# A change to a kernel

A Trainium2 kernel in raw Bass. Each change is traced through the code before it is run; then its result is given, and at the end why.

## The inputs

From the reference program:

~~~python
kernel_name = 'mk_perceiver_d1_seqx_r2_19bc0a'
~~~

The reference program's inputs, by name, type and shape:

~~~text
x: float32 [8, 64, 512]
ctx_1024: float32 [8, 1601, 512]
L0_xattn_Wq: float32 [512, 512]
L0_xattn_bq: float32 [512]
L0_xattn_Wk: float32 [512, 512]
L0_xattn_bk: float32 [512]
L0_xattn_Wv: float32 [512, 512]
L0_xattn_bv: float32 [512]
L0_xattn_Wo: float32 [512, 512]
L0_xattn_bo: float32 [512]
L0_attn_W_qkv: float32 [512, 1536]
L0_attn_b_qkv: float32 [1536]
L0_attn_W_out: float32 [512, 512]
L0_attn_b_out: float32 [512]
L0_ffn_w_gate: float32 [1408, 512]
L0_ffn_w_up: float32 [1408, 512]
L0_ffn_w_down: float32 [512, 1408]
~~~

## The kernel

This version passes the check below. Parts that the changes do not touch are left out, as marked.

~~~python
from contextlib import ExitStack
import numpy as np
import concourse.bass as bass
from concourse import mybir
F32 = mybir.dt.float32
F32R = mybir.dt.float32r
U32 = mybir.dt.uint32
ALU = mybir.AluOpType
ACT = mybir.ActivationFunctionType
AX_X = mybir.AxisListType.X
P = 128
BATCH, SEQ, D = 8, 64, 512
NT = BATCH * SEQ // P
NG = 2
KT = D // P
HEADS, DH = 16, 32
FREQ = SEQ // 2
TOPK = 4
FF = 1408
NFT = FF // P
QB = 16
CHUNKS = [(0, 512), (512, 512), (1024, 384)]
C_FWD, C_ID = 0, 128
C_EARLY = 256
C_CORR, C_DW, C_INVC, C_INVS, C_MASK, C_IND, C_IOTA, C_ONE, C_ROWS = 0, 256, 640, 896, 1152, 1156, 1158, 1222, 1224
NBIAS = 5
C_LATE = C_ROWS + NBIAS * P
TWO22 = float(2 ** 22)
GRID = 1.5 * TWO22
TOWARDS_ZERO = float(np.float32(1.0) - np.float32(2.0 ** -24))
def tables():
    t = np.arange(SEQ)
    f = np.arange(FREQ)
    ang = 2 * np.pi * np.outer(t, f) / SEQ
    alt = np.where(t % 2 == 0, 1.0, -1.0)
    cos, sin = np.cos(ang), np.sin(ang)
    sin_n = sin.copy()
    sin_n[:, 0] = alt
    early = np.zeros((P, C_EARLY))
    for b in range(2):
        r = slice(b * SEQ, (b + 1) * SEQ)
        early[r, C_FWD + b * FREQ:C_FWD + (b + 1) * FREQ] = cos / SEQ
        early[r, C_FWD + 64 + b * FREQ:C_FWD + 64 + (b + 1) * FREQ] = sin_n / SEQ
    early[:, C_ID:C_ID + P] = np.eye(P)
    late = np.zeros((P, C_LATE))
    scale = 64.0 * 2 / DH
    corr = np.zeros((4, FREQ, SEQ))
    corr[0] = scale * cos.T
    corr[1] = scale * cos.T
    corr[2] = scale * sin.T
    corr[3] = -scale * sin.T
    corr[0, 0] = scale / 2
    corr[1, 0] = scale / 2 * alt
    for i in range(4):
        late[:, C_CORR + i * 64:C_CORR + (i + 1) * 64] = np.tile(corr[i], (4, 1))
    cos_n = cos.copy()
    cos_n[:, 0] = alt
    for i, m in enumerate((cos, cos_n, sin)):
        late[:SEQ, C_DW + i * P:C_DW + (i + 1) * P] = np.tile(m, (1, 4))
    inv_c, inv_s = 2 * cos.T.copy(), 2 * sin.T.copy()
    inv_c[0], inv_s[0] = 1.0, alt
    for b in range(4):
        r = slice(b * FREQ, (b + 1) * FREQ)
        late[r, C_INVC + b * SEQ:C_INVC + (b + 1) * SEQ] = inv_c
        late[r, C_INVS + b * SEQ:C_INVS + (b + 1) * SEQ] = inv_s
        late[r, C_MASK + b] = 1.0
    late[:SEQ, C_IND] = 1.0
    late[SEQ:, C_IND + 1] = 1.0
    late[:, C_IOTA:C_IOTA + SEQ] = t
    late[:, C_ONE] = 1.0
    for i in range(3):
        late[i, C_ROWS + i * P:C_ROWS + (i + 1) * P:FREQ] = 1.0
    for i in range(3, NBIAS):
        late[i, C_ROWS + i * P:C_ROWS + (i + 1) * P] = 1.0
    return early.astype(np.float32), late.astype(np.float32)
NU = 2 * NFT + 4 * len(CHUNKS)
UX = 3
def unit_width(u):
    return CHUNKS[(u - 2 * NFT) % 3][1] if u >= 2 * NFT else D
def build_order():
    o = [("ctx_dft", 0), ("ln_a", 0), ("x_dft", 0), ("bias_rows", 0)]
    done = [0, 0, 0]
    def settle():
        if done[1] < done[0]:
            o.append(("u2", done[1]))
            done[1] += 1
    def quant(n):
        for _ in range(n):
            if done[0] - done[2] == UX and done[0] < NU:
                turn(1)
            if done[0] < NU:
                o.append(("u1", done[0]))
                done[0] += 1
            if done[0] > done[1] + 1 or (done[0] == NU and done[1] < NU):
                o.append(("u2", done[1]))
                done[1] += 1
    def turn(n):
        for _ in range(n):
            if done[2] < done[1]:
                o.append(("wt", done[2]))
                done[2] += 1
    o += [("k", 0), ("k", 1), ("k", 2), ("k", 3), ("q", 0), ("q", 1)]
    quant(2)
    o += [("prod", 0), ("prod", 1), ("spec", 0), ("q", 2)]
    quant(1)
    o += [("corr", 0), ("topk", 0), ("q", 3), ("prod", 2), ("prod", 3), ("spec", 1), ("v", 0), ("wT", 0)]
    quant(2)
    o += [("v", 1), ("ab", 0), ("corr", 1), ("topk", 1), ("v", 2), ("o", 0), ("wT", 1)]
    quant(2)
    turn(3)
    o += [("v", 3), ("ab", 1), ("ot", 0), ("ot", 1), ("o", 1)]
    quant(2)
    o += [("y", 0), ("y", 1), ("ot", 2), ("ot", 3), ("ln_b", 0), ("y", 2), ("y", 3)]
    quant(1)
    turn(3)
    o += [("xT", 0), ("xT", 1), ("ln_b", 1), ("kv", 0), ("kv", 1), ("kn", 0)]
    quant(3)
    o += [("qT", 0), ("qT", 1), ("xT", 2), ("xT", 3), ("kvT", 0), ("qn", 0), ("aT", 0), ("aT", 1)]
    quant(2)
    turn(4)
    o += [("kv", 2), ("kv", 3), ("kn", 1)]
    quant(3)
    o += [("z", 0), ("z", 1), ("qT", 2), ("qT", 3), ("kvT", 1), ("qn", 1), ("aT", 2), ("aT", 3)]
    o += [("ln_c", 0)]
    quant(1)
    o += [("z", 2), ("z", 3)]
    quant(22 - done[0] if done[0] < 22 else 0)
    quant(1)
    settle()
    turn(NU)
    o += [("qx1", 0), ("qx1", 1), ("qx2", 0), ("qx2", 1), ("xq", 0), ("xq", 1), ("ln_c", 1)]
    turn(NU)
    def gate_up(t, fill):
        for c in range(3):
            o.append(("gu", (t, c)))
            if c:
                o.append(("qh1", (t, c - 1)))
            if fill:
                quant(fill)
                settle()
                turn(fill)
            if c:
                o.append(("qh2", (t, c - 1)))
        o.append(("qh1", (t, 2)))
        o.append(("qh2", (t, 2)))
    def down(t):
        for c in range(3):
            o.append(("hT", (t, c)))
        o.append(("dn", t))
    gate_up(0, 2)
    o += [("qx1", 2), ("qx1", 3), ("qx2", 2), ("qx2", 3), ("xq", 2), ("xq", 3)]
    gate_up(1, 2)
    quant(NU)
    turn(NU)
    down(0)
    gate_up(2, 0)
    down(1)
    gate_up(3, 0)
    down(2)
    down(3)
    assert done == [NU] * 3, done
    first = [(s[:-1], i) for s, i in o if s in ("u1", "qx1", "qh1")]
    second = [(s[:-1], i) for s, i in o if s in ("u2", "qx2", "qh2")]
    for n, k in enumerate(first[:-3]):
        assert o.index((k[0] + "2", k[1])) < o.index((first[n + 3][0] + "1", first[n + 3][1])), k
    return o, first, second
def perceiver_layer(nc, x, ctx, Wq, bq, Wk, bk, Wv, bv, Wo, bo, W_qkv, b_qkv, W_out, b_out,
                    w_gate, w_up, w_down, early, late, out):
    order, first, second = build_order()
    job = {k: n for n, k in enumerate(first)}
    rounded = {k: n + 1 for n, k in enumerate(second)}
    NA = 3
    NS = 4
    RAW = 4
    stack = ExitStack()
    with stack:
        def sb(name, shape, dt=F32):
            return stack.enter_context(nc.sbuf_tensor(name, shape, dt))
        def sem(name):
            return stack.enter_context(nc.semaphore(name))
        x_sb = sb("x_sb", [P, NT, D])
        xb_sb = sb("xb_sb", [P, NT, D])
        ctx_v = sb("ctx_v", [P, NT, D])
        xn = sb("xn", [P, NT, D])
        xh = sb("xh", [P, KT, D])
        ch = sb("ch", [P, KT, D])
        kf = sb("kf", [P, NG, 2, D])
        of = kf
        oT = xh
        early_sb = sb("early_sb", [P, C_EARLY])
        late_sb = sb("late_sb", [P, C_LATE])
        wqkvA = sb("wqkvA", [P, 3, KT, D])
        wo_sb = sb("wo_sb", [P, KT, D])
        wB = sb("wB", [P, KT * 4 * D])
        wgu = sb("wgu", [P, 2, KT, FF])
        raw = sb("raw", [P, RAW, D])
        ux = sb("ux", [P, UX, D])
        va = sb("va", [P, NA, D])
        scl = sb("scl", [P, NS, D // QB])
        rcp = sb("rcp", [P, D // QB])
        amx = sb("amx", [P, D // QB])
# ... lines 202 to 205 left out
        rows = sb("rows", [NBIAS, NBIAS * P], F32R)
        bqc = sb("bqc", [P, KT])
# ... lines 208 to 229 left out
        pick = sb("pick", [64, TOPK, SEQ])
        wsh = sb("wsh", [64, SEQ])
        wshT = sb("wshT", [64, 64])
        gains = sb("gains", [P, 3, HEADS])
        prod = xn
        tmp_o = xn
        wq_sb, wk_sb, wv_sb = (wqkvA[:, i, :, :] for i in range(3))
        wd_sb = wqkvA[:, :, :, :].rearrange("p a k n -> p (a k n)")[:, 0:NFT * D].rearrange("p (j n) -> p j n", n=D)
        wqkv_sb = wB[:, 0:KT * 3 * D].rearrange("p (k n) -> p k n", k=KT)
        wout_sb = wB[:, KT * 3 * D:].rearrange("p (k n) -> p k n", k=KT)
        h_sb = wB[:, 0:2 * FF].rearrange("p (a n) -> p a n", a=2)
        hT_sb = wB[:, 2 * FF:4 * FF].rearrange("p (a j n) -> p a j n", a=2, n=P)
        silu = wB[:, 4 * FF:4 * FF + 2 * D].rearrange("p (a n) -> p a n", a=2)
        xT = xh[:, :, :].rearrange("p k (g n) -> p g k n", g=NG)
        sqT = ch[:, :, :].rearrange("p k (g n) -> p g k n", g=NG)
        aT = ctx_v[:, :, :].rearrange("p k (g n) -> p g k n", g=NG)
# ... lines 246 to 251 left out
        banks = [stack.enter_context(nc.psum_tensor(f"bank{i}", [P, 512], F32)) for i in range(8)]
        names = ["pe_ch", "pe_xh", "pe_k", "pe_q", "pe_corr", "pe_wT", "pe_ab", "pe_v", "pe_ot", "pe_y", "pe_xT",
# ... lines 254 to 260 left out
                 "dve_out", "dve_raw", "pool_xbo", "pool_xb1", "pool_w"]
        s = {n: sem(n) for n in names}
        ld = {n: sem("ld_" + n) for n in
              ["ctx0", "ctx1", "ctx2", "ctx3", "x0", "x1", "x2", "x3", "early", "late", "wk", "wq", "wv", "wo",
               "wqkv", "wout", "rows", "bqc", "bo", "bout"]}
        ld_raw = [sem(f"ld_raw{i}") for i in range(RAW)]
        stored = sem("stored")
        uses = []
        for st, i in order:
# ... lines 270 to 275 left out
        def freed(key):
            st, i = key
            if st in ("gu", "g", "u", "hT"):
                i = 3 * i[0] + i[1]
            return {"ch": ("act_ch", i + 1), "xh": ("act_xh", i + 1), "k": ("act_k", i + 1),
                    "q": ("dve_prod", i + 1), "corr": ("dve_corr", i + 1), "wT": ("dve_wshT", i + 1),
                    "ab": ("dve_gains", i + 1), "v": ("act_v", i + 1), "ot": ("act_ot", i + 1),
                    "y": ("dve_x1", i + 1), "xT": ("act_xT", i + 1), "kk": ("act_ksq", i + 1),
                    "vv": ("dve_kv", i + 1), "qT": ("dve_aT", 2 * i + 2), "kvT": ("dve_kvc", i + 1),
                    "ssq": ("dve_ssq", i + 1), "z": ("dve_x2", i + 1), "xq": ("act_xq", i + 1),
                    "g": ("act_silu", i + 1), "u": ("dve_h", i + 1), "hT": ("act_hT", i + 1),
                    "dn": ("dve_out", i + 1), "wt": ("act_wt", i + 1)}[st]
        def bank(key):
            return banks[slot[key]]
        def raw_of(u):
            if u < NFT:
                return w_gate[u * P:(u + 1) * P, :]
            if u < 2 * NFT:
                return w_up[(u - NFT) * P:(u - NFT + 1) * P, :]
            r, c = divmod(u - 2 * NFT, 3)
            a, n = CHUNKS[c]
            return w_down[r * P:(r + 1) * P, a:a + n]
        def in_work(kind, i):
            if kind == "u":
                return ux[:, i % UX, 0:unit_width(i)], unit_width(i)
            if kind == "qx":
                return xn[:, i, :], D
            t, c = i
            a, w = CHUNKS[c]
            return h_sb[:, t % 2, a:a + w], w
        block = stack.enter_context(nc.Block())
        @block.sync
        def _(sp):
            def load(name, dst, src):
                sp.dma_start(dst, src).then_inc(ld[name], 16)
            def load_raw(u):
                if u >= RAW:
                    sp.wait_ge(s["dve_raw"], u - RAW + 1)
                sp.dma_start(raw[:, u % RAW, 0:unit_width(u)], raw_of(u)).then_inc(ld_raw[u % RAW], 16)
            def rows_of(w):
                return w.rearrange("(k p) n -> p k n", p=P)
            ctx_rows = [ctx[2 * t:2 * t + 2, 0:SEQ, :] for t in range(NT)]
            load("early", early_sb[:, :], early)
            for t in range(NT):
                for b in range(2):
                    src = ctx[2 * t + b, 0:SEQ, :]
                    sp.dma_start(ctx_v[b * SEQ:(b + 1) * SEQ, t, :], src).then_inc(ld[f"ctx{t}"], 16)
            load("wk", wk_sb, rows_of(Wk))
            for t in range(NT):
                load(f"x{t}", x_sb[:, t, :], x[2 * t:2 * t + 2, :, :].rearrange("b t d -> (b t) d"))
            load("wq", wq_sb, rows_of(Wq))
            load("wv", wv_sb, rows_of(Wv))
            load("late", late_sb[:, :], late)
            for u in range(RAW):
                load_raw(u)
            load("wo", wo_sb[:, :, :], rows_of(Wo))
            load("wqkv", wqkv_sb, rows_of(W_qkv))
            load("wout", wout_sb, rows_of(W_out))
            for u in range(RAW, NU):
                load_raw(u)
            for t in range(NT):
                sp.wait_ge(s["dve_out"], t + 1)
                sp.dma_start(out[2 * t:2 * t + 2, :, :].rearrange("b t d -> (b t) d"),
                             x_sb[:, t, :]).then_inc(stored, 16)
            sp.wait_ge(stored, 16 * NT)
        @block.gpsimd
        def _(pool):
            def row(v):
                return v.rearrange("(a n) -> a n", a=1)
            for i, b in enumerate((bq, bk, bv, b_qkv[D:2 * D], b_qkv[2 * D:3 * D])):
                pool.dma_start(bias_raw[i:i + 1, :], row(b)).then_inc(ld["rows"], 16)
            pool.dma_start(bo_bc[:, :], row(bo).broadcast_to([P, D])).then_inc(ld["bo"], 16)
            with nc.allow_non_contiguous_dma(reason="512 bias values laid over the partitions"):
                pool.dma_start(bqc[:, :], b_qkv[0:D].rearrange("(k p) -> p k", p=P)).then_inc(ld["bqc"], 16)
            pool.wait_ge(ld["bo"], 16)
            for t in range(NT):
                pool.wait_ge(ld[f"x{t}"], 16)
                pool.tensor_tensor(xb_sb[:, t, :], x_sb[:, t, :], bo_bc[:, :], ALU.add).then_inc(s["pool_xbo"], 1)
            pool.wait_ge(s["pool_xbo"], NT)
            pool.dma_start(bo_bc[:, :], row(b_out).broadcast_to([P, D])).then_inc(ld["bout"], 16)
            for st, i in order:
                if st == "u2":
                    n, w = job[("u", i)], unit_width(i)
                    pool.wait_ge(s["dve_round"], rounded[("u", i)])
                    piece = ux[:, i % UX, 0:w].rearrange("p (b e) -> p b e", e=QB)
                    pool.tensor_tensor(piece, piece,
                                       scl[:, n % NS, 0:w // QB].unsqueeze(2).broadcast_to([P, w // QB, QB]),
                                       ALU.mult).then_inc(s["pool_w"], 1)
                elif st == "y":
                    pool.wait_ge(ld["bout"], 16)
                    pool.wait_ge(s["dve_x1"], i + 1)
                    pool.tensor_tensor(xb_sb[:, i, :], x_sb[:, i, :], bo_bc[:, :], ALU.add)\
                        .then_inc(s["pool_xb1"], 1)
        @block.scalar
        def _(act):
            def copy(dst, src):
                return act.activation(dst, src, ACT.Copy)
            sqrts = [0]
            def sqrt_of(dst, src):
                sqrts[0] += 1
                act.activation(dst, src, ACT.Sqrt).then_inc(s["act_sd"], 1)
            for st, i in order:
# ... lines 378 to 445 left out
                elif st == "hT":
                    t, c = i
                    a, w = CHUNKS[c]
                    act.wait_ge(s["pe_hT"], 3 * t + c + 1)
                    if t >= 2:
                        act.wait_ge(s["pe_dn"], t - 1)
                    copy(hT_sb[:, t % 2, a // P:(a + w) // P, :],
                         bank(("hT", i))[:, 0:w].rearrange("p (j n) -> p j n", n=P)).then_inc(s["act_hT"], 1)
                elif st in ("u1", "qx1", "qh1"):
                    n = job[(st[:-1], i)]
                    src, w = in_work(st[:-1], i)
                    act.wait_ge(s["dve_norm"], n + 1)
                    if n >= NA:
                        act.wait_ge(s["dve_round"], rounded[first[n - NA]])
                    act.activation(va[:, n % NA, 0:w], src, ACT.Abs, scale=TWO22).then_inc(s["act_abs"], 1)
                elif st == "wt":
                    act.wait_ge(s["pe_wt"], i + 1)
                    w = unit_width(i)
                    src = bank(("wt", i))[:, 0:w].rearrange("p (j n) -> p j n", n=P)
# ... lines 465 to 473 left out
        def _(dve):
            links = [0]
            def link(ins):
                links[0] += 1
                ins.then_inc(s["dve"], 1)
                dve.wait_ge(s["dve"], links[0])
            sqrts = [0]
            def rsqrt(dst, v, root):
                sqrts[0] += 1
                dve.wait_ge(s["act_sd"], sqrts[0])
                n = root.shape[1]
                link(dve.reciprocal(dst, root))
                link(dve.tensor_tensor(tmp[:, 0:n], dst, dst, ALU.mult))
                link(dve.tensor_tensor(tmp[:, 0:n], tmp[:, 0:n], v, ALU.mult))
                link(dve.tensor_scalar(tmp[:, 0:n], tmp[:, 0:n], -0.5, 1.5, ALU.mult, ALU.add))
                link(dve.tensor_tensor(dst, dst, tmp[:, 0:n], ALU.mult))
            def layer_norm(t0, t1, ready, done):
                for t in range(t0, t1):
                    ready(t)
                    ins = dve.bn_stats(stats[:, t, :], x_sb[:, t, :])
                    link(ins)
                for t in range(t0, t1):
                    ins = dve.bn_aggr(mv[:, t, :], stats[:, t, :])
                link(ins)
                dve.tensor_scalar(var[:, t0:t1], mv[:, t0:t1, 1], 1e-5, None, ALU.add).then_inc(s["dve_var"], 1)
                rsqrt(rs[:, t0:t1], var[:, t0:t1], sd[:, t0:t1])
                for t in range(t0, t1):
                    dve.tensor_scalar(xn[:, t, :], x_sb[:, t, :], mv[:, t, 0:1], rs[:, t:t + 1],
                                      ALU.subtract, ALU.mult).then_inc(s[done], 1)
            def blocks(ap):
                return ap.rearrange("p (b e) -> p b e", e=QB)
            def spread(ap, n, e):
                return ap.unsqueeze(2).broadcast_to([P, n, e])
            def normalise(n, src, dst, w):
                nb = w // QB
                sc = scl[:, n % NS, 0:nb]
                if n >= NS:
                    used = sum(1 for k in first[:n - NS + 1] if k[0] == "u")
                    if used:
                        dve.wait_ge(s["pool_w"], used)
                link(dve.tensor_reduce(amx[:, 0:nb], blocks(src), AX_X, ALU.max, apply_absolute_value=True))
                link(dve.tensor_scalar(sc, amx[:, 0:nb], 1.0 / 6.0, 1e-12, ALU.mult, ALU.max))
                link(dve.reciprocal(rcp[:, 0:nb], sc))
                dve.scalar_tensor_tensor(blocks(dst), blocks(src), -TOWARDS_ZERO, spread(rcp[:, 0:nb], nb, QB),
                                         ALU.mult, ALU.mult).then_inc(s["dve_norm"], 1)
            def round_grid(n, buf, w):
                a = va[:, n % NA, 0:w]
                dve.wait_ge(s["act_abs"], n + 1)
                link(dve.scalar_tensor_tensor(buf, a, GRID, buf, ALU.max, ALU.add))
                dve.scalar_tensor_tensor(buf, a, GRID, buf, ALU.max, ALU.subtract).then_inc(s["dve_round"], 1)
            for st, i in order:
                if st == "ln_a":
                    layer_norm(0, NT, lambda t: dve.wait_ge(ld[f"x{t}"], 16), "dve_xn_a")
                elif st == "bias_rows":
                    dve.wait_ge(ld["late"], 16)
                    dve.tensor_copy(rows[:, :], late_sb[0:NBIAS, C_ROWS:C_ROWS + NBIAS * P]).then_inc(s["dve_rows"], 1)
                    dve.wait_ge(s["act_bias"], 1)
                    dve.tensor_tensor(bias_lo[:, :], bias_raw[:, :], bias_hi[:, :].bitcast(F32),
                                      ALU.subtract).then_inc(s["dve_rows"], 1)
                elif st == "prod":
                    g, c = divmod(i, 2)
# ... lines 535 to 540 left out
                    dve.tensor_tensor(prod[:, cross, :], bank(("q", i))[:, :], kf[:, g, 1 - c, :],
                                      ALU.mult).then_inc(s["dve_prod"], 1)
                elif st == "spec":
                    dve.wait_ge(s["dve_prod"], 2 * i + 2)
                    if i:
# ... lines 546 to 554 left out
                    dve.tensor_copy(corr_sb[:, :], bank(("corr", i))[0:64, 0:SEQ]).then_inc(s["dve_corr"], 1)
                elif st == "topk":
# ... lines 557 to 561 left out
                    link(dve.tensor_tensor(pick[:, :, :],
# ... lines 563 to 567 left out
                    link(dve.tensor_tensor(pick[:, :, :], pick[:, :, :],
                                           ex[:, :].unsqueeze(2).broadcast_to([64, TOPK, SEQ]), ALU.mult))
                    link(dve.reciprocal(exr[:, :], exs[:, :]))
                    link(dve.tensor_reduce(wsh[:, :], pick[:, :, :].rearrange("p k s -> p s k"), AX_X, ALU.add))
# ... lines 572 to 578 left out
                    dve.tensor_copy(wshT[:, :], bank(("wT", i))[0:64, 0:64]).then_inc(s["dve_wshT"], 1)
# ... lines 580 to 592 left out
                    def heads(ap):
                        return ap.rearrange("p (h d) -> p h d", d=DH)
# ... lines 595 to 650 left out
                elif st == "ln_c":
                    layer_norm(2 * i, 2 * i + 2, lambda t: dve.wait_ge(s["dve_x2"], t + 1), "dve_xn_c")
                elif st == "u1":
                    n = job[("u", i)]
                    w = unit_width(i)
                    dve.wait_ge(ld_raw[i % RAW], 16 * (i // RAW + 1))
                    if i >= UX:
                        dve.wait_ge(s["pe_wt"], i - UX + 1)
                    normalise(n, raw[:, i % RAW, 0:w], ux[:, i % UX, 0:w], w)
                    dve.wait_ge(s["dve_norm"], n + 1)
                    dve.sem_inc(s["dve_raw"], 1)
                elif st == "u2":
                    round_grid(job[("u", i)], *in_work("u", i))
                elif st == "qx1":
                    n = job[("qx", i)]
                    dve.wait_ge(s["dve_xn_c"], i + 1)
                    normalise(n, xn[:, i, :], xn[:, i, :], D)
                elif st in ("qx2", "qh2"):
                    kind = st[:-1]
                    n = job[(kind, i)]
                    buf, w = in_work(kind, i)
                    round_grid(n, buf, w)
                    dve.wait_ge(s["dve_round"], rounded[(kind, i)])
                    dve.tensor_tensor(blocks(buf), blocks(buf), spread(scl[:, n % NS, 0:w // QB], w // QB, QB),
                                      ALU.mult).then_inc(s["dve_xq" if kind == "qx" else "dve_hq"], 1)
                elif st == "gu":
# ... lines 677 to 681 left out
                    if t >= 2:
                        dve.wait_ge(s["pe_hT"], 3 * (t - 2) + c + 1)
                    dve.tensor_tensor(h_sb[:, t % 2, a:a + w], bank(("u", i))[:, 0:w], silu[:, n % 2, 0:w],
                                      ALU.mult).then_inc(s["dve_h"], 1)
                elif st == "qh1":
                    t, c = i
                    dve.wait_ge(s["dve_h"], 3 * t + c + 1)
                    buf, w = in_work("qh", i)
                    normalise(job[("qh", i)], buf, buf, w)
                elif st == "dn":
                    dve.wait_ge(s["pe_dn"], i + 1)
                    dve.tensor_tensor(x_sb[:, i, :], bank(("dn", i))[:, :], x_sb[:, i, :],
                                      ALU.add).then_inc(s["dve_out"], 1)
        @block.tensor
        def _(pe):
            last_use = {}
            def claim(key):
                b = slot[key]
                if b in last_use:
                    name, value = freed(last_use[b])
                    pe.wait_ge(s[name], value)
                last_use[b] = key
                return banks[b]
            def mm(dst, lhsT, rhs, start, stop):
                return pe.matmul(dst, lhsT, rhs, start=start, stop=stop)
            def spectrum(name, src, ready, done):
                dst = [claim((name, k)) for k in range(KT)]
                for t in range(NT):
                    ready(t)
                    for k in range(KT):
                        view = dst[k][:, :].rearrange("p (c n) -> p c n", c=2)[:, :, t * 64:(t + 1) * 64]
                        ins = mm(view, src[:, t, k * P:(k + 1) * P], fwd, True, True)
                        if t == NT - 1:
                            ins.then_inc(s[done], 1)
            def add_bias(dst, i):
                pick_rows = rows[:, i * P:(i + 1) * P]
                mm(dst, pick_rows, bias_hi[:, :], False, False)
                return mm(dst, pick_rows, bias_lo[:, :], False, True)
            def project(key, spec, w, bias_at, done):
                st, i = key
                g, c = divmod(i, 2)
                dst = claim(key)[:, :]
                for k in range(KT):
                    ins = mm(dst, spec[:, k, c * 256 + g * P:c * 256 + (g + 1) * P], w[:, k, :],
                             k == 0, k == KT - 1 and c == 1)
                if c == 0:
                    ins = add_bias(dst, bias_at)
                ins.then_inc(s[done], 1)
            def transposes(dst, srcs):
                for j, src in enumerate(srcs):
                    ins = pe.transpose(dst[:, j * P:(j + 1) * P], src, ident)
                return ins
            for st, i in order:
# ... lines 735 to 847 left out
                elif st == "hT":
                    t, c = i
                    a, w = CHUNKS[c]
                    dst = claim((st, i))
                    pe.wait_ge(s["dve_hq"], 3 * t + c + 1)
                    transposes(dst, [h_sb[:, t % 2, a + j:a + j + P] for j in range(0, w, P)])\
                        .then_inc(s["pe_hT"], 1)
                elif st == "dn":
                    dst = claim((st, i))
                    pe.wait_ge(s["act_hT"], 3 * i + 3)
                    pe.wait_ge(s["act_wt"], NU)
                    for j in range(NFT):
                        ins = mm(dst[:, :], hT_sb[:, i % 2, j, :], wd_sb[:, j, :], j == 0, j == NFT - 1)
# ... lines 861 to 866 left out
_INS = ["x", "ctx_1024", "L0_xattn_Wq", "L0_xattn_bq", "L0_xattn_Wk", "L0_xattn_bk", "L0_xattn_Wv", "L0_xattn_bv",
        "L0_xattn_Wo", "L0_xattn_bo", "L0_attn_W_qkv", "L0_attn_b_qkv", "L0_attn_W_out", "L0_attn_b_out",
        "L0_ffn_w_gate", "L0_ffn_w_up", "L0_ffn_w_down"]
def kernel(**inputs):
# ... lines 871 to 873 left out
    early, late = tables()
    arrays, args = {}, []
    for name, a in [(n, inputs[n]) for n in _INS] + [("early", early), ("late", late)]:
        a = np.ascontiguousarray(a)
        arrays[f"in_{name}"] = a
        args.append(nc.dram_tensor(f"in_{name}", a.shape, mybir.dt.from_np(a.dtype), kind="ExternalInput").ap())
    args.append(nc.dram_tensor("out_0", (BATCH, SEQ, D), F32, kind="ExternalOutput").ap())
# ... lines 881 to 884 left out
~~~

## The check

Each version is built for the chip and then run in the instruction-level simulator with its race detector on. The run must end, and the outputs must be finite and agree with the reference within bounds. A version can fail by a data race, a semaphore race, a deadlock, NaN or inf, wrong values, a read of memory that it has not written, or a refusal by the build. The simulator fills memory that was never written with NaN and refuses most reads of bytes that still belong to an earlier tile.

## Change 1, to the kernel above

~~~diff
--- before.py
+++ after.py
@@ -22,9 +22,9 @@
 CHUNKS = [(0, 512), (512, 512), (1024, 384)]
 C_FWD, C_ID = 0, 128
 C_EARLY = 256
-C_CORR, C_DW, C_INVC, C_INVS, C_MASK, C_IND, C_IOTA, C_ONE, C_ROWS = 0, 256, 640, 896, 1152, 1156, 1158, 1222, 1224
+C_CORR, C_DW, C_INVC, C_INVS, C_MASK, C_IND, C_IOTA, C_ONE = 0, 256, 640, 896, 1152, 1156, 1158, 1222
 NBIAS = 5
-C_LATE = C_ROWS + NBIAS * P
+C_LATE = 1224
 TWO22 = float(2 ** 22)
 GRID = 1.5 * TWO22
 TOWARDS_ZERO = float(np.float32(1.0) - np.float32(2.0 ** -24))
@@ -68,108 +68,91 @@
     late[SEQ:, C_IND + 1] = 1.0
     late[:, C_IOTA:C_IOTA + SEQ] = t
     late[:, C_ONE] = 1.0
+    rows = np.zeros((NBIAS, NBIAS * P))
     for i in range(3):
-        late[i, C_ROWS + i * P:C_ROWS + (i + 1) * P:FREQ] = 1.0
+        rows[i, i * P:(i + 1) * P:FREQ] = 1.0
     for i in range(3, NBIAS):
-        late[i, C_ROWS + i * P:C_ROWS + (i + 1) * P] = 1.0
-    return early.astype(np.float32), late.astype(np.float32)
+        rows[i, i * P:(i + 1) * P] = 1.0
+    return early.astype(np.float32), late.astype(np.float32), rows.astype(np.float32)
 NU = 2 * NFT + 4 * len(CHUNKS)
 UX = 3
 def unit_width(u):
     return CHUNKS[(u - 2 * NFT) % 3][1] if u >= 2 * NFT else D
 def build_order():
-    o = [("ctx_dft", 0), ("ln_a", 0), ("x_dft", 0), ("bias_rows", 0)]
-    done = [0, 0, 0]
+    o = []
+    jobs = []
+    turned = [0]
+    pieces = [0]
+    def push(job):
+        o.append(("quant", (job, jobs[-1] if jobs and jobs[-1] else None)))
+        jobs.append(job)
     def settle():
-        if done[1] < done[0]:
-            o.append(("u2", done[1]))
-            done[1] += 1
+        if jobs and jobs[-1]:
+            o.append(("quant", (None, jobs[-1])))
+            jobs.append(None)
     def quant(n):
         for _ in range(n):
-            if done[0] - done[2] == UX and done[0] < NU:
-                turn(1)
-            if done[0] < NU:
-                o.append(("u1", done[0]))
-                done[0] += 1
-            if done[0] > done[1] + 1 or (done[0] == NU and done[1] < NU):
-                o.append(("u2", done[1]))
-                done[1] += 1
+            if pieces[0] < NU:
+                if pieces[0] - turned[0] == UX:
+                    turn(1)
+                push(("u", pieces[0]))
+                pieces[0] += 1
     def turn(n):
         for _ in range(n):
-            if done[2] < done[1]:
-                o.append(("wt", done[2]))
-                done[2] += 1
-    o += [("k", 0), ("k", 1), ("k", 2), ("k", 3), ("q", 0), ("q", 1)]
-    quant(2)
-    o += [("prod", 0), ("prod", 1), ("spec", 0), ("q", 2)]
-    quant(1)
-    o += [("corr", 0), ("topk", 0), ("q", 3), ("prod", 2), ("prod", 3), ("spec", 1), ("v", 0), ("wT", 0)]
-    quant(2)
-    o += [("v", 1), ("ab", 0), ("corr", 1), ("topk", 1), ("v", 2), ("o", 0), ("wT", 1)]
-    quant(2)
-    turn(3)
-    o += [("v", 3), ("ab", 1), ("ot", 0), ("ot", 1), ("o", 1)]
-    quant(2)
-    o += [("y", 0), ("y", 1), ("ot", 2), ("ot", 3), ("ln_b", 0), ("y", 2), ("y", 3)]
-    quant(1)
-    turn(3)
-    o += [("xT", 0), ("xT", 1), ("ln_b", 1), ("kv", 0), ("kv", 1), ("kn", 0)]
-    quant(3)
-    o += [("qT", 0), ("qT", 1), ("xT", 2), ("xT", 3), ("kvT", 0), ("qn", 0), ("aT", 0), ("aT", 1)]
-    quant(2)
-    turn(4)
-    o += [("kv", 2), ("kv", 3), ("kn", 1)]
-    quant(3)
-    o += [("z", 0), ("z", 1), ("qT", 2), ("qT", 3), ("kvT", 1), ("qn", 1), ("aT", 2), ("aT", 3)]
-    o += [("ln_c", 0)]
-    quant(1)
-    o += [("z", 2), ("z", 3)]
-    quant(22 - done[0] if done[0] < 22 else 0)
-    quant(1)
-    settle()
-    turn(NU)
-    o += [("qx1", 0), ("qx1", 1), ("qx2", 0), ("qx2", 1), ("xq", 0), ("xq", 1), ("ln_c", 1)]
-    turn(NU)
-    def gate_up(t, fill):
+            if turned[0] < pieces[0]:
+                if jobs[-1] == ("u", turned[0]):
+                    settle()
+                o.append(("wt", turned[0]))
+                turned[0] += 1
+    def run(text):
+        for w in text.split():
+            if w[:2] == "u*":
+                quant(int(w[2:]))
+            elif w[:2] == "t*":
+                turn(int(w[2:]))
+            elif w == "settle":
+                settle()
+            elif w[:2] == "qx":
+                push(("qx", int(w[2:])))
+            elif w[:2] == "qh":
+                push(("qh", (int(w[2]), int(w[3]))))
+            elif w[:2] in ("gu", "hT"):
+                o.append((w[:2], (int(w[2]), int(w[3]))))
+            else:
+                o.append((w.rstrip("0123456789"), int(w[len(w.rstrip("0123456789")):])))
+    run(SCHEDULE + _gated())
+    jobs = [j for j in jobs if j]
+    assert turned[0] == NU
+    return o, jobs
+SCHEDULE = """
+    ctx_dft0 bias_rows0 k0 ln_a0 k1 k2 k3 x_dft0 u*2
+    q0 u*1 prod0 q1 prod1 spec0 u*1 q2 corr0 topk0 prod2 u*1 q3 wT0 prod3 spec1 u*1
+    v0 ab0 corr1 topk1 u*1 v1 wT1 o0 v2 ab1 u*1 v3 ot0 ot1 o1 u*1
+    y0 y1 ln_b0 u*1 ot2 ot3 y2 y3 u*1 ln_b1 xT0 xT1 kv0 u*2 kv1 kn0 qT0 qT1 u*1 kvT0 qn0 aT0 aT1
+    xT2 xT3 kv2 u*1 z0 z1 ln_c0 kv3 kn1 qx0 qx1 settle qT2 qT3 kvT1 qn1 aT2 aT3
+    u*1 xq0 xq1 z2 z3 ln_c1 u*22
+"""
+def _gated():
+    text = []
+    for t in range(NT):
         for c in range(3):
-            o.append(("gu", (t, c)))
-            if c:
-                o.append(("qh1", (t, c - 1)))
-            if fill:
-                quant(fill)
-                settle()
-                turn(fill)
-            if c:
-                o.append(("qh2", (t, c - 1)))
-        o.append(("qh1", (t, 2)))
-        o.append(("qh2", (t, 2)))
-    def down(t):
-        for c in range(3):
-            o.append(("hT", (t, c)))
-        o.append(("dn", t))
-    gate_up(0, 2)
-    o += [("qx1", 2), ("qx1", 3), ("qx2", 2), ("qx2", 3), ("xq", 2), ("xq", 3)]
-    gate_up(1, 2)
-    quant(NU)
-    turn(NU)
-    down(0)
-    gate_up(2, 0)
-    down(1)
-    gate_up(3, 0)
-    down(2)
-    down(3)
-    assert done == [NU] * 3, done
-    first = [(s[:-1], i) for s, i in o if s in ("u1", "qx1", "qh1")]
-    second = [(s[:-1], i) for s, i in o if s in ("u2", "qx2", "qh2")]
-    for n, k in enumerate(first[:-3]):
-        assert o.index((k[0] + "2", k[1])) < o.index((first[n + 3][0] + "1", first[n + 3][1])), k
-    return o, first, second
+            if t == 1 and c == 1:
+                text.append("xq2 xq3")
+            text.append(f"gu{t}{c} " + ("u*1 " if t or c else "") + f"qh{t}{c}" + (" u*1" if t or c else ""))
+            if t == 0 and c == 1:
+                text.append("qx2 qx3")
+        text.append("settle")
+        if t == 2:
+            text.append("u*12 t*40 hT00 hT01 hT02 dn0")
+        if t == 3:
+            for d in (1, 2, 3):
+                text.append(" ".join(f"hT{d}{c}" for c in range(3)) + f" dn{d}")
+    return " ".join(text)
 def perceiver_layer(nc, x, ctx, Wq, bq, Wk, bk, Wv, bv, Wo, bo, W_qkv, b_qkv, W_out, b_out,
-                    w_gate, w_up, w_down, early, late, out):
-    order, first, second = build_order()
-    job = {k: n for n, k in enumerate(first)}
-    rounded = {k: n + 1 for n, k in enumerate(second)}
-    NA = 3
+                    w_gate, w_up, w_down, early, late, pick, out):
+    order, jobs = build_order()
+    job = {k: n for n, k in enumerate(jobs)}
+    NA = 2
     NS = 4
     RAW = 4
     stack = ExitStack()
@@ -203,6 +186,7 @@
         bias_raw = sb("bias_raw", [NBIAS, D])
         bias_hi = sb("bias_hi", [NBIAS, D], F32R)
         bias_lo = sb("bias_lo", [NBIAS, D], F32R)
+        rows_raw = sb("rows_raw", [NBIAS, NBIAS * P])
         rows = sb("rows", [NBIAS, NBIAS * P], F32R)
         bqc = sb("bqc", [P, KT])
         stats = sb("stats", [P, NT, 6])
@@ -227,7 +211,7 @@
         ex = sb("ex", [64, TOPK])
         exs = sb("exs", [64, 1])
         exr = sb("exr", [64, 1])
-        pick = sb("pick", [64, TOPK, SEQ])
+        hits = sb("hits", [64, TOPK, SEQ])
         wsh = sb("wsh", [64, SEQ])
         wshT = sb("wshT", [64, 64])
         gains = sb("gains", [P, 3, HEADS])
@@ -237,9 +221,10 @@
         wd_sb = wqkvA[:, :, :, :].rearrange("p a k n -> p (a k n)")[:, 0:NFT * D].rearrange("p (j n) -> p j n", n=D)
         wqkv_sb = wB[:, 0:KT * 3 * D].rearrange("p (k n) -> p k n", k=KT)
         wout_sb = wB[:, KT * 3 * D:].rearrange("p (k n) -> p k n", k=KT)
-        h_sb = wB[:, 0:2 * FF].rearrange("p (a n) -> p a n", a=2)
-        hT_sb = wB[:, 2 * FF:4 * FF].rearrange("p (a j n) -> p a j n", a=2, n=P)
-        silu = wB[:, 4 * FF:4 * FF + 2 * D].rearrange("p (a n) -> p a n", a=2)
+        h_sb = wB[:, 0:NT * FF].rearrange("p (a n) -> p a n", a=NT)
+        hT_sb = [wB[:, NT * FF:(NT + 1) * FF].rearrange("p (j n) -> p j n", n=P),
+                 ctx_v[:, :, :].rearrange("p k n -> p (k n)")[:, 0:FF].rearrange("p (j n) -> p j n", n=P)]
+        silu = kf[:, 0, :, :]
         xT = xh[:, :, :].rearrange("p k (g n) -> p g k n", g=NG)
         sqT = ch[:, :, :].rearrange("p k (g n) -> p g k n", g=NG)
         aT = ctx_v[:, :, :].rearrange("p k (g n) -> p g k n", g=NG)
@@ -258,11 +243,11 @@
                  "dve", "dve_var", "dve_xn_a", "dve_prod", "dve_pbd", "dve_corr", "dve_negm", "dve_wsh", "dve_wshT",
                  "dve_gains", "dve_o", "dve_x1", "dve_xn_b", "dve_rows", "dve_kv", "dve_rkind", "dve_kvc",
                  "dve_ssq", "dve_aT", "dve_x2", "dve_xn_c", "dve_norm", "dve_round", "dve_xq", "dve_h", "dve_hq",
-                 "dve_out", "dve_raw", "pool_xbo", "pool_xb1", "pool_w"]
+                 "dve_out", "pool_xbo", "pool_xb1", "pool_w"]
         s = {n: sem(n) for n in names}
         ld = {n: sem("ld_" + n) for n in
               ["ctx0", "ctx1", "ctx2", "ctx3", "x0", "x1", "x2", "x3", "early", "late", "wk", "wq", "wv", "wo",
-               "wqkv", "wout", "rows", "bqc", "bo", "bout"]}
+               "wqkv", "wout", "rows", "pick", "bqc", "bo", "bout"]}
         ld_raw = [sem(f"ld_raw{i}") for i in range(RAW)]
         stored = sem("stored")
         uses = []
@@ -302,7 +287,7 @@
                 return xn[:, i, :], D
             t, c = i
             a, w = CHUNKS[c]
-            return h_sb[:, t % 2, a:a + w], w
+            return h_sb[:, t, a:a + w], w
         block = stack.enter_context(nc.Block())
         @block.sync
         def _(sp):
@@ -310,28 +295,34 @@
                 sp.dma_start(dst, src).then_inc(ld[name], 16)
             def load_raw(u):
                 if u >= RAW:
-                    sp.wait_ge(s["dve_raw"], u - RAW + 1)
+                    sp.wait_ge(s["dve_norm"], job[("u", u - RAW)] + 1)
                 sp.dma_start(raw[:, u % RAW, 0:unit_width(u)], raw_of(u)).then_inc(ld_raw[u % RAW], 16)
             def rows_of(w):
                 return w.rearrange("(k p) n -> p k n", p=P)
-            ctx_rows = [ctx[2 * t:2 * t + 2, 0:SEQ, :] for t in range(NT)]
             load("early", early_sb[:, :], early)
             for t in range(NT):
                 for b in range(2):
-                    src = ctx[2 * t + b, 0:SEQ, :]
-                    sp.dma_start(ctx_v[b * SEQ:(b + 1) * SEQ, t, :], src).then_inc(ld[f"ctx{t}"], 16)
+                    sp.dma_start(ctx_v[b * SEQ:(b + 1) * SEQ, t, :], ctx[2 * t + b, 0:SEQ, :])\
+                        .then_inc(ld[f"ctx{t}"], 16)
             load("wk", wk_sb, rows_of(Wk))
             for t in range(NT):
                 load(f"x{t}", x_sb[:, t, :], x[2 * t:2 * t + 2, :, :].rearrange("b t d -> (b t) d"))
+            load_raw(0)
             load("wq", wq_sb, rows_of(Wq))
+            load_raw(1)
+            load_raw(2)
+            load("late", late_sb[:, :], late)
+            load_raw(3)
             load("wv", wv_sb, rows_of(Wv))
-            load("late", late_sb[:, :], late)
-            for u in range(RAW):
-                load_raw(u)
+            load_raw(4)
+            load_raw(5)
             load("wo", wo_sb[:, :, :], rows_of(Wo))
+            load_raw(6)
             load("wqkv", wqkv_sb, rows_of(W_qkv))
+            load_raw(7)
+            load_raw(8)
             load("wout", wout_sb, rows_of(W_out))
-            for u in range(RAW, NU):
+            for u in range(9, NU):
                 load_raw(u)
             for t in range(NT):
                 sp.wait_ge(s["dve_out"], t + 1)
@@ -342,6 +333,7 @@
         def _(pool):
             def row(v):
                 return v.rearrange("(a n) -> a n", a=1)
+            pool.dma_start(rows_raw[:, :], pick).then_inc(ld["pick"], 16)
             for i, b in enumerate((bq, bk, bv, b_qkv[D:2 * D], b_qkv[2 * D:3 * D])):
                 pool.dma_start(bias_raw[i:i + 1, :], row(b)).then_inc(ld["rows"], 16)
             pool.dma_start(bo_bc[:, :], row(bo).broadcast_to([P, D])).then_inc(ld["bo"], 16)
@@ -354,9 +346,10 @@
             pool.wait_ge(s["pool_xbo"], NT)
             pool.dma_start(bo_bc[:, :], row(b_out).broadcast_to([P, D])).then_inc(ld["bout"], 16)
             for st, i in order:
-                if st == "u2":
-                    n, w = job[("u", i)], unit_width(i)
-                    pool.wait_ge(s["dve_round"], rounded[("u", i)])
+                if st == "quant" and i[1] and i[1][0] == "u":
+                    n, i = job[i[1]], i[1][1]
+                    w = unit_width(i)
+                    pool.wait_ge(s["dve_round"], n + 1)
                     piece = ux[:, i % UX, 0:w].rearrange("p (b e) -> p b e", e=QB)
                     pool.tensor_tensor(piece, piece,
                                        scl[:, n % NS, 0:w // QB].unsqueeze(2).broadcast_to([P, w // QB, QB]),
@@ -449,14 +442,14 @@
                     act.wait_ge(s["pe_hT"], 3 * t + c + 1)
                     if t >= 2:
                         act.wait_ge(s["pe_dn"], t - 1)
-                    copy(hT_sb[:, t % 2, a // P:(a + w) // P, :],
+                    copy(hT_sb[t % 2][:, a // P:(a + w) // P, :],
                          bank(("hT", i))[:, 0:w].rearrange("p (j n) -> p j n", n=P)).then_inc(s["act_hT"], 1)
-                elif st in ("u1", "qx1", "qh1"):
-                    n = job[(st[:-1], i)]
-                    src, w = in_work(st[:-1], i)
+                elif st == "quant" and i[0]:
+                    n = job[i[0]]
+                    src, w = in_work(*i[0])
                     act.wait_ge(s["dve_norm"], n + 1)
                     if n >= NA:
-                        act.wait_ge(s["dve_round"], rounded[first[n - NA]])
+                        act.wait_ge(s["dve_round"], n - NA + 1)
                     act.activation(va[:, n % NA, 0:w], src, ACT.Abs, scale=TWO22).then_inc(s["act_abs"], 1)
                 elif st == "wt":
                     act.wait_ge(s["pe_wt"], i + 1)
@@ -504,29 +497,63 @@
                 return ap.rearrange("p (b e) -> p b e", e=QB)
             def spread(ap, n, e):
                 return ap.unsqueeze(2).broadcast_to([P, n, e])
-            def normalise(n, src, dst, w):
-                nb = w // QB
-                sc = scl[:, n % NS, 0:nb]
-                if n >= NS:
-                    used = sum(1 for k in first[:n - NS + 1] if k[0] == "u")
+            def mark(ins):
+                links[0] += 1
+                ins.then_inc(s["dve"], 1)
+                return links[0]
+            def seen(value):
+                dve.wait_ge(s["dve"], value)
+            def quantise(new, old):
+                if new:
+                    kind, i = new
+                    n = job[new]
+                    dst, w = in_work(kind, i)
+                    src, nb = dst, w // QB
+                    sc = scl[:, n % NS, 0:nb]
+                    if kind == "u":
+                        src = raw[:, i % RAW, 0:w]
+                        dve.wait_ge(ld_raw[i % RAW], 16 * (i // RAW + 1))
+                        if i >= UX:
+                            dve.wait_ge(s["pe_wt"], i - UX + 1)
+                    elif kind == "qx":
+                        dve.wait_ge(s["dve_xn_c"], i + 1)
+                    else:
+                        dve.wait_ge(s["dve_h"], 3 * i[0] + i[1] + 1)
+                    used = sum(1 for k in jobs[:max(n - NS + 1, 0)] if k[0] == "u")
                     if used:
                         dve.wait_ge(s["pool_w"], used)
-                link(dve.tensor_reduce(amx[:, 0:nb], blocks(src), AX_X, ALU.max, apply_absolute_value=True))
-                link(dve.tensor_scalar(sc, amx[:, 0:nb], 1.0 / 6.0, 1e-12, ALU.mult, ALU.max))
-                link(dve.reciprocal(rcp[:, 0:nb], sc))
-                dve.scalar_tensor_tensor(blocks(dst), blocks(src), -TOWARDS_ZERO, spread(rcp[:, 0:nb], nb, QB),
-                                         ALU.mult, ALU.mult).then_inc(s["dve_norm"], 1)
-            def round_grid(n, buf, w):
-                a = va[:, n % NA, 0:w]
-                dve.wait_ge(s["act_abs"], n + 1)
-                link(dve.scalar_tensor_tensor(buf, a, GRID, buf, ALU.max, ALU.add))
-                dve.scalar_tensor_tensor(buf, a, GRID, buf, ALU.max, ALU.subtract).then_inc(s["dve_round"], 1)
+                    reduced = mark(dve.tensor_reduce(amx[:, 0:nb], blocks(src), AX_X, ALU.max,
+                                                     apply_absolute_value=True))
+                if old:
+                    m = job[old]
+                    buf, ow = in_work(*old)
+                    a = va[:, m % NA, 0:ow]
+                    dve.wait_ge(s["act_abs"], m + 1)
+                    shifted = mark(dve.scalar_tensor_tensor(buf, a, GRID, buf, ALU.max, ALU.add))
+                if new:
+                    seen(reduced)
+                    scaled = mark(dve.tensor_scalar(sc, amx[:, 0:nb], 1.0 / 6.0, 1e-12, ALU.mult, ALU.max))
+                if old:
+                    seen(shifted)
+                    dve.scalar_tensor_tensor(buf, a, GRID, buf, ALU.max, ALU.subtract).then_inc(s["dve_round"], 1)
+                if new:
+                    seen(scaled)
+                    inverted = mark(dve.reciprocal(rcp[:, 0:nb], sc))
+                if old and old[0] != "u":
+                    dve.wait_ge(s["dve_round"], m + 1)
+                    dve.tensor_tensor(blocks(buf), blocks(buf), spread(scl[:, m % NS, 0:ow // QB], ow // QB, QB),
+                                      ALU.mult).then_inc(s["dve_xq" if old[0] == "qx" else "dve_hq"], 1)
+                if new:
+                    seen(inverted)
+                    dve.scalar_tensor_tensor(blocks(dst), blocks(src), -TOWARDS_ZERO,
+                                             spread(rcp[:, 0:nb], nb, QB), ALU.mult, ALU.mult)\
+                        .then_inc(s["dve_norm"], 1)
             for st, i in order:
                 if st == "ln_a":
                     layer_norm(0, NT, lambda t: dve.wait_ge(ld[f"x{t}"], 16), "dve_xn_a")
                 elif st == "bias_rows":
-                    dve.wait_ge(ld["late"], 16)
-                    dve.tensor_copy(rows[:, :], late_sb[0:NBIAS, C_ROWS:C_ROWS + NBIAS * P]).then_inc(s["dve_rows"], 1)
+                    dve.wait_ge(ld["pick"], 16)
+                    dve.tensor_copy(rows[:, :], rows_raw[:, :]).then_inc(s["dve_rows"], 1)
                     dve.wait_ge(s["act_bias"], 1)
                     dve.tensor_tensor(bias_lo[:, :], bias_raw[:, :], bias_hi[:, :].bitcast(F32),
                                       ALU.subtract).then_inc(s["dve_rows"], 1)
@@ -542,6 +569,7 @@
                                       ALU.mult).then_inc(s["dve_prod"], 1)
                 elif st == "spec":
                     dve.wait_ge(s["dve_prod"], 2 * i + 2)
+                    dve.wait_ge(ld["late"], 16)
                     if i:
                         dve.wait_ge(s["pe_corr"], i)
                     link(dve.tensor_reduce(sums[:, :, :].rearrange("p a h -> p (a h)"),
@@ -559,16 +587,16 @@
                     dve.tensor_scalar(negm[:, :], top[:, 0:1], -1.0, None, ALU.mult).then_inc(s["dve_negm"], 1)
                     link(dve.max_index(topi[:, :], top[:, :], corr_sb[:, :]))
                     link(dve.tensor_copy(topf[:, :], topi[:, :]))
-                    link(dve.tensor_tensor(pick[:, :, :],
+                    link(dve.tensor_tensor(hits[:, :, :],
                                            late_sb[0:64, C_IOTA:C_IOTA + SEQ].unsqueeze(1)
                                            .broadcast_to([64, TOPK, SEQ]),
                                            topf[:, 0:TOPK].unsqueeze(2).broadcast_to([64, TOPK, SEQ]),
                                            ALU.is_equal))
                     dve.wait_ge(s["act_exp"], i + 1)
-                    link(dve.tensor_tensor(pick[:, :, :], pick[:, :, :],
+                    link(dve.tensor_tensor(hits[:, :, :], hits[:, :, :],
                                            ex[:, :].unsqueeze(2).broadcast_to([64, TOPK, SEQ]), ALU.mult))
                     link(dve.reciprocal(exr[:, :], exs[:, :]))
-                    link(dve.tensor_reduce(wsh[:, :], pick[:, :, :].rearrange("p k s -> p s k"), AX_X, ALU.add))
+                    link(dve.tensor_reduce(wsh[:, :], hits[:, :, :].rearrange("p k s -> p s k"), AX_X, ALU.add))
                     if i:
                         dve.wait_ge(s["pe_wT"], i)
                     dve.tensor_scalar(wsh[:, :], wsh[:, :], exr[:, 0:1], None, ALU.mult).then_inc(s["dve_wsh"], 1)
@@ -650,44 +678,16 @@
                                              ALU.mult, ALU.add).then_inc(s["dve_x2"], 1)
                 elif st == "ln_c":
                     layer_norm(2 * i, 2 * i + 2, lambda t: dve.wait_ge(s["dve_x2"], t + 1), "dve_xn_c")
-                elif st == "u1":
-                    n = job[("u", i)]
-                    w = unit_width(i)
-                    dve.wait_ge(ld_raw[i % RAW], 16 * (i // RAW + 1))
-                    if i >= UX:
-                        dve.wait_ge(s["pe_wt"], i - UX + 1)
-                    normalise(n, raw[:, i % RAW, 0:w], ux[:, i % UX, 0:w], w)
-                    dve.wait_ge(s["dve_norm"], n + 1)
-                    dve.sem_inc(s["dve_raw"], 1)
-                elif st == "u2":
-                    round_grid(job[("u", i)], *in_work("u", i))
-                elif st == "qx1":
-                    n = job[("qx", i)]
-                    dve.wait_ge(s["dve_xn_c"], i + 1)
-                    normalise(n, xn[:, i, :], xn[:, i, :], D)
-                elif st in ("qx2", "qh2"):
-                    kind = st[:-1]
-                    n = job[(kind, i)]
-                    buf, w = in_work(kind, i)
-                    round_grid(n, buf, w)
-                    dve.wait_ge(s["dve_round"], rounded[(kind, i)])
-                    dve.tensor_tensor(blocks(buf), blocks(buf), spread(scl[:, n % NS, 0:w // QB], w // QB, QB),
-                                      ALU.mult).then_inc(s["dve_xq" if kind == "qx" else "dve_hq"], 1)
+                elif st == "quant":
+                    quantise(*i)
                 elif st == "gu":
                     t, c = i
                     n = 3 * t + c
                     a, w = CHUNKS[c]
                     dve.wait_ge(s["pe_u"], n + 1)
                     dve.wait_ge(s["act_silu"], n + 1)
-                    if t >= 2:
-                        dve.wait_ge(s["pe_hT"], 3 * (t - 2) + c + 1)
-                    dve.tensor_tensor(h_sb[:, t % 2, a:a + w], bank(("u", i))[:, 0:w], silu[:, n % 2, 0:w],
+                    dve.tensor_tensor(h_sb[:, t, a:a + w], bank(("u", i))[:, 0:w], silu[:, n % 2, 0:w],
                                       ALU.mult).then_inc(s["dve_h"], 1)
-                elif st == "qh1":
-                    t, c = i
-                    dve.wait_ge(s["dve_h"], 3 * t + c + 1)
-                    buf, w = in_work("qh", i)
-                    normalise(job[("qh", i)], buf, buf, w)
                 elif st == "dn":
                     dve.wait_ge(s["pe_dn"], i + 1)
                     dve.tensor_tensor(x_sb[:, i, :], bank(("dn", i))[:, :], x_sb[:, i, :],
@@ -850,14 +850,14 @@
                     a, w = CHUNKS[c]
                     dst = claim((st, i))
                     pe.wait_ge(s["dve_hq"], 3 * t + c + 1)
-                    transposes(dst, [h_sb[:, t % 2, a + j:a + j + P] for j in range(0, w, P)])\
+                    transposes(dst, [h_sb[:, t, a + j:a + j + P] for j in range(0, w, P)])\
                         .then_inc(s["pe_hT"], 1)
                 elif st == "dn":
                     dst = claim((st, i))
                     pe.wait_ge(s["act_hT"], 3 * i + 3)
                     pe.wait_ge(s["act_wt"], NU)
                     for j in range(NFT):
-                        ins = mm(dst[:, :], hT_sb[:, i % 2, j, :], wd_sb[:, j, :], j == 0, j == NFT - 1)
+                        ins = mm(dst[:, :], hT_sb[i % 2][:, j, :], wd_sb[:, j, :], j == 0, j == NFT - 1)
                     ins.then_inc(s["pe_dn"], 1)
                 elif st == "wt":
                     dst = claim((st, i))
@@ -871,9 +871,9 @@
     import concourse.bacc as _bacc
     from concourse.bass_utils import run_bass_kernel_spmd as _run
     nc = _bacc.Bacc("TRN2", target_bir_lowering=False, num_devices=1)
-    early, late = tables()
+    early, late, rows = tables()
     arrays, args = {}, []
-    for name, a in [(n, inputs[n]) for n in _INS] + [("early", early), ("late", late)]:
+    for name, a in [(n, inputs[n]) for n in _INS] + [("early", early), ("late", late), ("rows", rows)]:
         a = np.ascontiguousarray(a)
         arrays[f"in_{name}"] = a
         args.append(nc.dram_tensor(f"in_{name}", a.shape, mybir.dt.from_np(a.dtype), kind="ExternalInput").ap())
~~~

### Trace

1. Hunks in order.
   - Constants: the `rows` table leaves `late`, and `C_LATE` becomes 1224.
   - `tables()`: returns a third array `rows`.
   - `build_order`: text schedule, and fused `quant` entries `(new, old)`.
   - Signature gains `pick`; `NA` goes 3→2; `rounded` is gone.
   - Buffers: `rows_raw` is added, `pick`→`hits`, `h_sb` has four tiles, `hT_sb[1]` lies in `ctx_v`, and `silu` lies in `kf`.
   - Semaphores: `dve_raw` removed, `ld["pick"]` added.
   - SP: loads interleaved with `load_raw`.
   - Pool: pick load and a `quant` branch. ACT: `quant` and `hT` branches.
   - DVE: `quantise`, a moved `late` wait, and no `pe_hT` wait in `gu`.
   - PE: new `h_sb`/`hT_sb` indices. `kernel`: one more argument.

2. Space and tables. `late_sb` shrinks by 640 floats and `rows_raw` adds 640, so the net is zero; `va` shrinks by 2048 bytes. `C_ONE` is 1222, inside 1224. Arguments run `early, late, rows, out`, matching `early, late, pick, out`. The name `pick` no longer names an SBUF tensor, and the printed uses became `hits`. `rows_raw` is written by Pool's DMA and read after `dve.wait_ge(ld["pick"], 16)`.

3. Who now waits for `late`? The old wait sat in `bias_rows`. The new one sits in `spec`, ahead of the visible mask and iota work. `ctx_dft`, `k`, `q` and `prod` show no `late_sb` operand. PE's `corr` depends on the product of `spec`. The PE and ACT bodies are left out, but no printed line reads `late_sb` earlier.

4. Does the schedule parse? `q0` takes the else branch and gives `("q",0)`; `qx0`, `gu00`, `hT00` and `u*2` hit their own branches; `x_dft0` strips to `x_dft`.
   Counting pieces: line one gives 2, then 4, 3, 5 and 1 bring it to 15, and the single `u*1` makes 16. `u*22` would reach 38, but `if pieces[0] < NU` stops at 34. Forced turns leave `turned` at 31, so wt 0..30 precede `gu00`, which needs pieces 0..21. Later `u*1` and `u*12` do nothing, and `t*40` turns 31..33 before `dn0`. The assertion `turned[0] == NU` holds.

5. Is a piece rounded before its `wt`? Piece k is `old` in the next push. With UX = 3, `turn(1)` for piece i-3 comes just before push i, and piece i-3 was rounded no later than push i-2. Piece 33 is rounded by `qh00`. PE's `wt` can therefore always be fed by Pool.

6. Job numbering. Each pushed job becomes `old` exactly once, in order, so round m is increment m+1. ACT for n waits `dve_round >= n-1`, which says job n-2 has finished with `va[n%2]`. For n=2 that is 1, job 0. This is right for NA=2. DVE at slot n waits `act_abs` for n-1, which ACT issues at the earlier slot; no cycle.

7. `quantise`, middle trip. The reduce marks L and the shift marks L+1; `seen(L)` guards `amx`, `seen(L+1)` guards the subtract, and `scaled` and `inverted` guard `sc` and `rcp`. Every mark has been waited for by the end, so a following `link` counts correctly. The Trainium skill's VectorE page says same-engine read-after-write needs a wait; each such pair has one. The activation product waits `dve_round >= m+1`.
   Could `rcp` be rewritten while the previous scaling still reads it? Before the reciprocal the `act_abs` wait for n-1 has passed, and ACT had waited for `dve_norm` n. After a `settle`, the settle made that wait. Ordered.

8. `scl`, four slots. Job n overwrites n-4's scale; `used` counts u jobs in `jobs[:n-3]`, that is 0..n-4. For n=4 it is jobs[:1], value 1. If n-4 is a qx or qh job, its reader is an earlier DVE instruction, with the waits of later jobs between.

9. `ux` and `raw`. The write of `ux[i%3]` waits `pe_wt >= i-2`, so transposition of i-3 is done. SP refills `raw` after `dve_norm >= job+1`; the normalise at that count is the last reader. One DMA at a time is in flight per `ld_raw` semaphore, because the previous count was consumed first.

10. Can SP deadlock? `load_raw(4)` waits for u0, which needs early, ctx, wk, x and raw0, all queued before it. `load_raw(6)` waits u2, after `q0`; wq is queued. `load_raw(7)` waits u3, after `spec0`; late is queued. `load_raw(8)` waits u4, after `topk0`. wo, wqkv and wout follow, and `y`, `kv` and `z` come later than u4 and u5. No load is behind a job that needs it.

11. Aliases. `h_sb` covers floats 0..5631 of `wB` and `hT_sb[0]` covers 5632..7039, inside 8192. The last visible uses of `wqkv` and `wout` are up to `z3`; `gu00` waits `pe_u`, later on PE. The Trainium skill's TensorE page says matmuls complete in program order. `hT_sb[1]` overlies `aT`, read by `z`; it is written after `pe_hT`, later still. `silu` overlies `kf`/`of`, whose use as `of` ended at `ot3`; ACT itself evacuated `ot`.
   Dropping the `pe_hT` wait in `gu` is covered since each t has its own `h_sb` tile. `hT` for t≥2 still waits `pe_dn >= t-1`.

12. Reordered stages. `wT0` precedes `topk1`, which waits `pe_wT >= 1`. `o0` precedes `ab1`, so `gains` is consumed first. `spec0` precedes `prod2`. `xT0` follows `y3`, so `oT` (same bytes) has been read.
   `x_dft` after `k`: if banks go round in order, ch takes 0–3, k 4–7, and xh reuses 0–3 on `act_ch`. Bank assignment is left out.
   `ln_c0` now writes `xn` 0 and 1 before `kn1` and `qn1`. `xT0` and `xT1` read those rows earlier on PE, and `dve_x2` comes after `z`, later than them. `tmp_o`'s stage ended at `o1` by name.
   `xq0`/`xq1` now precede `z2`/`z3`; where `xq` is written is left out, so a clash with `aT` cannot be read here. `qT3` and `kv3` are already past on PE, so a destination in `xT` or `sqT` is not excluded by PE's order.

13. Tail: `gu20` needs xq2, placed before `gu11`. `dn0` follows all `wt` and hT02, `qh02` long done. Then hT1, dn1, hT2, dn2, hT3, dn3; `dve_out` comes in order.

14. Weighing: no printed line leads to a race, cycle or stale read. The riskiest new access is the interleaved `rcp`/`va` reuse with `NA = 2`, closed by `act.wait_ge(s["dve_round"], n - NA + 1)` and `dve.wait_ge(s["act_abs"], m + 1)`. The remaining doubt is the unseen destination of `xq`. The forecast is a pass.

Verdict before the run: it passes the check (chance of passing: 77 in 100).

### Result

The version passed the check.

## Why change 1 passed

A near version failed with a data race:

~~~text
RaceCondition: Single-core race (core 0)
READ(late_sb) without proper synchronization with prior op WRITE(late_sb) that updates ld_late to 16, but this READ only waited on ld_late >= 0. The prior op is SDMA packets on HWDGE queue of SP (qSPDynamicHW) engines 0,1,2,3,4,5,6,7,8,9,10,11,12,13,14,15 (#18 on engine 0).
Prior Instruction I-70 :  SP DMACopy out=[dt.float32@late_sb_set:[[1224, 128], [1, 1224]]] in=[dt.float32@in_late_set:[[1224, 128], [1, 1224]]] queue=qSPDynamicHW mode=Copy oob_is_err=True cce_op=AluOpType.bypass single_packet=False ant_dge_precooked=True  update:S[ld_late]+=16
[cut]
~~~

From that version to this one:

~~~diff
--- before.py
+++ after.py
@@ -570,4 +570,5 @@
                 elif st == "spec":
                     dve.wait_ge(s["dve_prod"], 2 * i + 2)
+                    dve.wait_ge(ld["late"], 16)
                     if i:
                         dve.wait_ge(s["pe_corr"], i)
~~~

The near version broke at `late_sb`. The old `bias_rows` ran `dve.wait_ge(ld["late"], 16)` because its copy read `late_sb`, and every later DVE read inherited that wait. The change fills `rows` from `rows_raw`, so `bias_rows` waits on `ld["pick"]` instead. The remaining `late_sb` readers need their own guard. That guard is the `dve.wait_ge(ld["late"], 16)` added in `spec`, before `spec0`'s first reduction. The printed iota read in `topk` follows on DVE.

The near version differs only by lacking that line. Its message says a READ of `late_sb` waited only on `ld_late >= 0`, while I-70, the SP DMACopy on `qSPDynamicHW`, writes `late_sb`. The reading instruction is cut from the message, so the reader is likely one of `spec`'s left-out lines or the iota read in `topk`.

Rule: where one load alone raises a semaphore, as with `ld["late"]`, that semaphore must reach its full 16 before any reader runs. The message shows it, and the Trainium skill's DMA page states that only the full 16 means all data landed. No run on a chip is shown.

In the SP queue `load("late", ...)` stands before `load_raw(3)`. That avoids a cycle, since the refill `load_raw(7)` waits for u3, which comes after `spec0`.

The trace in hindsight. Step 3 decided it: it asked who still waits for `late` and found the new wait in `spec`.

Step 3's "visible mask and iota work" is false: only the iota read is printed; no printed line reads `C_MASK` from `late_sb`. Step 10's "wo, wqkv and wout follow", said after `load_raw(8)`, is false: only wout does; wo is queued before `load_raw(6)` and wqkv before `load_raw(7)`. Its no-cycle conclusion stands. Step 11's "last visible uses of `wqkv` and `wout`" rests on left-out lines and the stage names: no printed line reads `wqkv_sb` or `wout_sb`.

Step 14 named `rcp`/`va` as riskiest; the near run points to `late_sb`.

Steps 3 and 12 rested on left-out PE and ACT lines. In the simulator, the pass settles their doubts about unseen `late_sb` readers, bank reuse and the destination of `xq`.

To carry over. When a change moves a table out of a shared load and drops the wait that the old reader made, list every remaining reader of that load and, for each engine that reads it, find the wait on its semaphore that now precedes the first of them, made by that engine or by another whose later increment it waits for.
